# A change to a kernel

A Trainium2 kernel in raw Bass. Each change is traced through the code before it is run; then its result is given, and at the end why.

## The inputs

From the reference program:

~~~python
kernel_name = 'mk_vit_tower_d1_tok_img256_r4_731083'
~~~

The reference program's inputs, by name, type and shape:

~~~text
x: float32 [64, 1, 224, 224]
L0_tok_weight: float32 [1600, 64]
L0_tok_bias: float32 [64]
L0_attn_w_qkv: float32 [192, 64]
L0_attn_b_qkv: float32 [192]
L0_attn_w_proj: float32 [64, 64]
L0_attn_b_proj: float32 [64]
L0_attn_scale: float32 []
L0_attn_riem_scale: float32 []
L0_attn_grassman_scale: float32 []
L0_attn_bn_gamma: float32 [24]
L0_attn_bn_beta: float32 [24]
L0_attn_bn_mean: float32 [24]
L0_attn_bn_var: float32 [24]
L0_attn_conv_w: float32 [8, 24]
L0_attn_conv_b: float32 [8]
L0_ffn_router_w1: float32 [64, 32]
L0_ffn_router_b1: float32 [32]
L0_ffn_router_w2: float32 [32, 6]
L0_ffn_router_b2: float32 [6]
L0_ffn_expert_w1: float32 [6, 64, 64]
L0_ffn_expert_b1: float32 [6, 64]
L0_ffn_expert_w2: float32 [6, 64, 64]
L0_ffn_expert_b2: float32 [6, 64]
L0_ffn_expert_w3: float32 [6, 64, 64]
L0_ffn_expert_b3: float32 [6, 64]
~~~

## The kernel

This version passes the check below. Parts that the changes do not touch are left out, as marked.

~~~python
from contextlib import ExitStack
import concourse.bass as bass
from concourse import mybir
B, IMG = 64, 224
PH, PW, SH, SW = 64, 25, 64, 12
NH = (IMG - PH) // SH + 1
NW = (IMG - PW) // SW + 1
N = NH * NW
C, H = 64, 8
D = C // H
E, RH = 6, 32
EPS = 1e-5
PAIRS = B // 2
COLS = PAIRS * N
GROUPS = 4
GP = PAIRS // GROUPS
GN = GP * N
NC4 = 4
NI = 13
HI = H * NI
XW = SW * (NW - 1) + PW + 1
SP = GP // 2
SN = SP * N
# ... lines 24 to 26 left out
TT = 2 * N
T2 = PAIRS // 2
BP = PAIRS // 2
BT = T2 // 2
E1 = E + 1
ROUTE_LOGITS = 3
# ... lines 33 to 44 left out
COL, NCOLS = _columns()
# ... lines 46 to 49 left out
def vit_tower_kernel(nc, x, wpack, out):
# ... lines 51 to 53 left out
    AX = mybir.AxisListType.X
    ds = bass.ds
    with ExitStack() as ctx:
        def sb(name, shape):
            return ctx.enter_context(nc.sbuf_tensor(name, shape, f32))
        bank = [ctx.enter_context(nc.psum_tensor(f"bank{i}", [128, 512], f32)) for i in range(8)]
        W = sb("weights", [128, NCOLS])
        def w(name, rows=128):
            a, b = COL[name]
            return W[0:rows, a:b]
        def vec(name, rows=128, n=1):
            a = COL["vec"][0] + VEC[name]
            return W[0:rows, a:a + n]
        ident = w("ident")
        h_sb = sb("h", [128, COLS])
        q_sb = sb("q", [128, COLS + 4])
# ... lines 70 to 94 left out
        cgram = part(0, D * 32)
        atop = part(0, D * 32)
# ... lines 97 to 100 left out
        ik = part(0, 2 * D * D)
        prods = part(0, D // 2 * 4 * D * D)
        mmat = part(0, 4 * D * D)
        bdm = part(0, BP * 128)
        at[0] = 0
        h1 = [part(0, GN) for _ in range(2)]
        h2 = [part(0, 3 * GN) for _ in range(2)]
        hb = [part(0, GN) for _ in range(2)]
        osb = part(0, B // 2 * C)
        wout = [part(0, E1 * C) for _ in range(2)]
# ... lines 111 to 120 left out
        w7 = part(1, 2 * T2 * E1)
# ... lines 122 to 124 left out
        S = {n: ctx.enter_context(nc.semaphore(n)) for n in """
            w_embed w_rest pix0 pix1 pix2 pix3 pix4 pix5 pix6 pix7 shifted0 shifted1 embed gelu_done prep sqv
            xc_done sq_done cen_mm var_mm std_done rcp_done xn_done
            zero_kbd zero_vbd zero_tok zero_bdm pads
            q_mm k_mm q_done k_done kbd_k tok_tr v_mm qk_tok_done v_tok_done
            gram_mm gmask_done cgram_done atop_cp atop_mm g_mm aug_done elim pivots sqrt_done lu linv_done sel_mm
# ... lines 131 to 138 left out
        def gcols(g):
            return slice(g * GN, (g + 1) * GN)
# ... lines 141 to 220 left out
        def pairs(eng, step, lo, hi):
            assert (hi - lo) % 2 == 0 and lo % 2 == 0
            with eng.Fori(0, (hi - lo) // 2) as i:
                for u in range(2):
                    step(2 * i + (lo + u), u, True)
        @block.scalar
        def _(act):
            def squares_ln(g, tag=""):
                act.wait_ge(S[f"xc{tag}_done"], g + 1)
                if g >= 2:
                    act.wait_ge(S[f"var{tag}_mm"], g - 1)
                nc.scalar.activation(slot(sq, g), slot(xc, g), ACT.Square).then_inc(S[f"sq{tag}_done"], 1)
            def std_ln(g, first_bank, tag=""):
                act.wait_ge(S[f"var{tag}_mm"], g + 1)
                if g >= 2:
                    act.wait_ge(S[f"xn{tag}_done"], g - 1)
                nc.scalar.activation(slot(rstd, g), bank[first_bank + g % 2][:, 0:GN], ACT.Sqrt,
                                     bias=vec("eps")).then_inc(S[f"std{tag}_done"], 1)
# ... lines 239 to 246 left out
            def q_and_k(g):
# ... lines 248 to 251 left out
                nc.scalar.activation(k_sb[:, gcols(g)], bank[7][:, 0:GN], ACT.Identity,
                                     bias=vec("bk")).then_inc(S["k_done"], 1)
            def tokens(t):
# ... lines 255 to 257 left out
                nc.scalar.activation(qk_tok[t % 2][0:N, :], bank[t % 2][0:N, :], ACT.Copy).then_inc(S["qk_tok_done"], 1)
# ... lines 259 to 264 left out
            def pivot_roots(b):
                act.wait_ge(S["pivots"], b + 1)
                nc.scalar.activation(small[:, 32:64], small[:, 0:32], ACT.Sqrt).then_inc(S["sqrt_done"], 1)
            def grass_keys(b):
                for g in (2 * b, 2 * b + 1):
                    act.wait_ge(S["kp_mm"], g + 1)
# ... lines 271 to 277 stand in the diff
            shift(0)
            shift(1)
# ... lines 280 to 297 left out
            for t in range(BT):
                tokens(t)
# ... lines 300 to 314 stand in the diff
                for b in range(2):
                    act.wait_ge(S["dots"], 2 * s + (b + 1))
# ... lines 317 to 328 left out
            def heads_out(s):
                act.wait_ge(S["ot_s"], s + 1)
                nc.scalar.activation(n_sb[:, ds(s * N, N)], bank[5][:, 0:N], ACT.Identity,
                                     bias=vec("bv")).then_inc(S["o_done"], 1)
            def step(s, u, steady=False):
                if steady or 2 <= s < PAIRS + 2:
# ... lines 335 to 342 stand in the diff
                    nc.scalar.activation(slot(rh, g)[0:2 * RH], bank[6 + g % 2][0:2 * RH, 0:GN], ACT.Relu,
                                         bias=vec("br1", 2 * RH)).then_inc(S["rh_done"], 1)
            def router_logits(b):
                for g in (2 * b, 2 * b + 1):
                    act.wait_ge(S["lg_mm"], g + 1)
                    if g >= 2:
                        act.wait_ge(S["lt_mm"], 1)
                    nc.scalar.activation(slot(lg, g)[0:2 * E], bank[6 + g % 2][0:2 * E, 0:GN], ACT.Identity,
                                         bias=vec("br2", 2 * E)).then_inc(S["lg_done"], 1)
            def router_exp(b, k):
                act.wait_ge(S["route"], b * ROUTE_ALL + (ROUTE_LOGITS, ROUTE_TOP)[k])
                nc.scalar.activation(rt[(1, 5)[k]][0:TT, :], rt[(0, 4)[k]][0:TT, :], ACT.Exp).then_inc(S["route_exp"], 1)
            def weights_out(b):
                for g in (2 * b, 2 * b + 1):
                    act.wait_ge(S["wt_mm"], g + 1)
                    if g >= 2:
# ... lines 359 to 420 stand in the diff
            def link(ins, name):
                count[name] = count.get(name, 0) + 1
                ins.then_inc(S[name], 1)
                dve.wait_ge(S[name], count[name])
# ... lines 425 to 428 left out
            def center(g, first_bank, tag=""):
# ... lines 430 to 433 left out
                nc.vector.tensor_copy(slot(xc, g), bank[first_bank + g % 2][:, 0:GN]).then_inc(S[f"xc{tag}_done"], 1)
            def normalise_ln(g, dst, tag=""):
                dve.wait_ge(S[f"std{tag}_done"], g + 1)
                nc.vector.reciprocal(slot(rstd, g), slot(rstd, g)).then_inc(S[f"rcp{tag}_done"], 1)
                dve.wait_ge(S[f"rcp{tag}_done"], g + 1)
                nc.vector.tensor_tensor(dst[:, gcols(g)], slot(xc, g), slot(rstd, g), ALU.mult).then_inc(S[f"xn{tag}_done"], 1)
            def gram_blocks(t):
# ... lines 441 to 444 left out
                for half in range(2):
                    r = slice(64 * half, 64 * half + 64)
                    src = bank[6 + t % 2][r, :].rearrange("p (a c) -> p a c", a=4)[:, :, 64 * half:64 * half + 64]
                    nc.vector.tensor_tensor(gm[r], src.rearrange("p a (h d) -> p a h d", d=D),
                                            w("headmask")[r].unsqueeze(1).unsqueeze(3).to_broadcast([64, 4, H, D]),
                                            ALU.mult).then_inc(S["gmask_done"], 1)
                dve.wait_ge(S["gmask_done"], 2 * (t + 1))
                if t == BT:
                    dve.wait_ge(S["g_mm"], 1)
                c = 4 * (t % BT)
                nc.vector.tensor_reduce(cgram.rearrange("p (d a) -> p a d", d=D)[:, c:c + 4, :],
                                        gm.rearrange("p a h d -> p a d h"), AX, ALU.add).then_inc(S["cgram_done"], 1)
# ... lines 457 to 464 left out
            def qr_load(b):
                if b == 0:
                    dve.wait_ge(S["w_rest"], 16)
                nc.vector.tensor_copy(A[:, :, :, 2 * D:3 * D],
                                      w("eye8").rearrange("p (d c) -> p d c", d=D).unsqueeze(1)
# ... lines 470 to 479 stand in the diff
                link(nc.vector.reciprocal(rc, A[:, :, j, j]), "elim")
                link(nc.vector.tensor_tensor(lrow[:, :, 0:m], A[:, :, j, j + 1:D],
                                             rc.unsqueeze(2).to_broadcast([128, 4, m]), ALU.mult), "elim")
# ... lines 483 to 487 left out
            def qr_scale(b):
# ... lines 489 to 511 left out
            def signed_inverse(b):
                link(nc.vector.tensor_scalar(sg, small[:, 96:128], 1.0, None, ALU.add), "lu")
                if b == 1:
                    dve.wait_ge(S["sel_mm"], 1)
                nc.vector.tensor_tensor(linv.rearrange("p (h j c) -> p h j c", h=4, j=D), A[:, :, :, 2 * D:3 * D],
                                        sg.rearrange("p (h d) -> p h d", h=4).unsqueeze(3).to_broadcast([128, 4, D, D]),
                                        ALU.mult).then_inc(S["linv_done"], 1)
            def q_times_k(b):
                dve.wait_ge(S["sel_mm"], b + 1)
# ... lines 521 to 528 stand in the diff
                                            iqv[:, :, j, :].unsqueeze(3).to_broadcast([128, 4, D, D]),
                                            ikv[:, :, j, :].unsqueeze(2).to_broadcast([128, 4, D, D]),
                                            ALU.mult).then_inc(S["mstep"], 1)
                count["mstep"] += J
                dve.wait_ge(S["mstep"], count["mstep"])
                link(nc.vector.tensor_tensor(prods[:, 0:512], prods[:, 0:512], prods[:, 512:1024], ALU.add), "mstep")
                link(nc.vector.tensor_tensor(mmat.rearrange("p (c h a) -> p h c a", c=D, h=4),
                                             prods[:, 0:256].rearrange("p (h c a) -> p h c a", h=4, c=D),
                                             prods[:, 256:512].rearrange("p (h c a) -> p h c a", h=4, c=D),
                                             ALU.add), "mstep")
            def block_m(b):
                dve.wait_ge(S["z_mm"], b + 1)
# ... lines 541 to 547 stand in the diff
                        dst = bdm[r, g * GP * 128:(g + 1) * GP * 128].rearrange("p (a c) -> p a c", c=128)
                        nc.vector.tensor_tensor(dst[:, :, 64 * half:64 * half + 64].rearrange("p a (h c) -> p a h c", c=D),
                                                z[r, g * GP:(g + 1) * GP, :].unsqueeze(2).to_broadcast([64, GP, H, D]),
                                                w("headmask")[r].unsqueeze(1).unsqueeze(3).to_broadcast([64, GP, H, D]),
                                                ALU.mult).then_inc(S["bd_done"], 1)
# ... lines 553 to 576 left out
            for t in range(BT):
                gram_blocks(t)
# ... lines 579 to 599 stand in the diff
                dve.wait_ge(S["tr_s"], s + 1)
                if wait:
                    dve.wait_ge(S["av_s"], s - 1)
                nc.vector.tensor_copy(pts[u][0:64 + N, :].rearrange("p (h c i) -> p c h i", h=H, c=NC4),
                                      bank[3][0:64 + N, 0:NC4 * HI].rearrange("p (c h i) -> p c h i", c=NC4, h=H))\
                    .then_inc(S["pt_s"], 1)
            def row_max(s, u, wait):
# ... lines 607 to 610 left out
                nc.vector.reduce_max(rmax[u][0:HI, :], a, AX).then_inc(S["rmax_s"], 1)
                dve.wait_ge(S["rmax_s"], s + 1)
                nc.vector.tensor_scalar(rmaxc[u][0:HI, :], rmax[u][0:HI, :], cvec, None, ALU.add).then_inc(S["rmaxc_s"], 1)
                dve.wait_ge(S["rmaxc_s"], s + 1)
                nc.vector.scalar_tensor_tensor(tb[u][0:HI, :].rearrange("p (a n) -> p a n", n=N), a, cvec,
                                               rmaxc[u][0:HI, :].unsqueeze(2).to_broadcast([HI, 8, N]),
                                               ALU.add, ALU.subtract).then_inc(S["sub_s"], 1)
            def normalise(s, u, wait):
# ... lines 619 to 624 left out
                dve.wait_ge(S["rsum_s"], s + 1)
                nc.vector.tensor_tensor(on[u][0:NC4 * NI, :].rearrange("p (g h d) -> p g h d", g=2, h=H),
# ... lines 627 to 638 stand in the diff
                    nc.vector.scalar_tensor_tensor(k_sb[:, gcols(g)], bank[6 + g % 2][:, 0:GN], vec("bproj"),
                                                   h_sb[:, gcols(g)], ALU.add, ALU.add).then_inc(S["h_attn"], 1)
# ... lines 641 to 647 left out
            def route_logits(b):
                lt = bank[6][0:TT, 0:NR].rearrange("p (t e) -> p t e", e=E)
                dve.wait_ge(S["lt_mm"], b + 1)
                link_r(nc.vector.reduce_max(r1[0][0:TT, :], lt, AX))
# ... lines 652 to 667 stand in the diff
            def route_weights(b):
                link_r(nc.vector.tensor_scalar(rt[3][0:TT, :], rt[3][0:TT, :], 2.0, None, ALU.is_lt))
# ... lines 670 to 676 left out
                assert count["route"] == (b + 1) * ROUTE_ALL
            def bias_and_residual(g):
                dve.wait_ge(S["b3_mm"], g + 1)
# ... lines 680 to 703 stand in the diff
                        eliminate(2 * s + 1)
                elif s == 4:
                    qr_scale(1)
                elif s < 9:
                    signs(2 * (s - 5))
                    signs(2 * (s - 5) + 1)
                    if s == 8:
                        signed_inverse(1)
                elif s == 10:
# ... lines 713 to 755 stand in the diff
                pe.wait_ge(S["shifted0"], e + 1)
                pe.wait_ge(S["shifted1"], e + 1)
# ... lines 758 to 760 left out
                if g == 3:
                    pe.wait_ge(S["qk_tok_done"], BT)
                for v in range(WO):
                    for half in range(2):
                        src = pix[e % 4][half][:, :, 2 * v + half:2 * v + half + SW * (NW - 1) + 1:SW]
                        last = nc.tensor.matmul(bank[g % 2][64 * half:64 * half + 64, (e % 2) * SN:(e % 2 + 1) * SN],
                                                w("tok")[:, v * C:(v + 1) * C], src, start=(v == 0), stop=(v == WO - 1))
                last.then_inc(S["embed"], 1)
# ... lines 769 to 790 left out
            def tokens(t):
                if t >= 2:
                    pe.wait_ge(S["qk_tok_done"], t - 1)
                for a in range(2):
                    c = slice((2 * t + a) * N, (2 * t + a + 1) * N)
                    for k, src in enumerate((q_sb, k_sb)):
                        last = nc.tensor.transpose(bank[t % 2][0:N, (2 * a + k) * 128:(2 * a + k + 1) * 128], src[:, c], ident)
                last.then_inc(S["tok_tr"], 1)
                if t >= 2:
                    pe.wait_ge(S["v_tok_done"], 2 * (t - 1))
                for a in range(2):
                    c = slice((2 * t + a) * N, (2 * t + a + 1) * N)
                    for half in range(2):
                        last = nc.tensor.matmul(bank[2 + t % 2][64 * half:64 * half + N, a * C:(a + 1) * C],
                                                n_sb[:, c], w("wv_a" if half == 0 else "wv_b"), start=True, stop=True)
                last.then_inc(S["v_mm"], 1)
            def gram(t):
                pe.wait_ge(S["qk_tok_done"], t + 1)
                if t >= 2:
                    pe.wait_ge(S["gmask_done"], 2 * (t - 1))
                for a in range(4):
# ... lines 812 to 818 stand in the diff
                pe.wait_ge(S["xc_done"], 3 + b)
                for t in range(b * BT, (b + 1) * BT):
# ... lines 821 to 826 stand in the diff
                    for r0 in range(0, 128, 32):
                        last = nc.tensor.matmul(dst[r0:r0 + 32, n * 32:(n + 1) * 32], src[:, n * 32:(n + 1) * 32],
                                                ident[:, r0:r0 + 32], start=True, stop=True)
                return last
            def qr_operands(b):
# ... lines 832 to 859 stand in the diff
                for g in (2 * b, 2 * b + 1):
                    pe.wait_ge(S["bd_done"], 4 * b + 2 * (g % 2) + 2)
                    if g % 2 == 1:
                        pe.wait_ge(S["bd_done"], 4 * b + 4)
# ... lines 864 to 870 stand in the diff
            embed(0)
            embed(1)
# ... lines 873 to 890 left out
            pe.wait_ge(S["v_tok_done"], 2 * BT)
            center(3, 2, "gelu_done", h_sb)
            pe.wait_ge(S["aug_done"], 3)
# ... lines 894 to 896 left out
            pe.wait_ge(S["std_done"], 4)
            for k in range(3):
# ... lines 899 to 913 stand in the diff
                    if wait:
                        pe.wait_ge(S["sq3"], 4 * s - (2 - 2 * b))
                    for c in range(2):
                        ch = 2 * b + c
                        last = nc.tensor.matmul(bank[b][0:HI, c * 4 * N:(c + 1) * 4 * N],
                                                qbd[u][:, ch * HI:(ch + 1) * HI], KBD[:, ds(s * 4 * N, 4 * N)],
                                                start=True, stop=True)
                    last.then_inc(S["dots"], 1)
            def mixing(s, u, wait):
# ... lines 923 to 926 left out
                for k, src in enumerate((er[u][0:HI, 0:8 * N], r[:, :, 0, :], r[:, :, 1, :])):
                    last = nc.tensor.matmul(bank[2][0:HI, 0:8 * N], convw[0:HI, k * HI:(k + 1) * HI], src,
                                            start=(k == 0), stop=(k == 2))
                last.then_inc(S["mix"], 1)
            def transposes(s, u, wait):
# ... lines 932 to 937 left out
                last.then_inc(S["tr_s"], 1)
            def values(s, u, wait):
# ... lines 940 to 943 left out
                for h in range(H):
                    last = nc.tensor.matmul(bank[4][0:NC4 * NI, h * V9:(h + 1) * V9],
                                            pts[u][0:64 + N, h * NC4 * NI:(h + 1) * NC4 * NI],
                                            VBD[0:64 + N, ds(s * (H * V9) + h * V9, V9)], start=True, stop=True)
                last.then_inc(S["av_s"], 1)
            def out_transposes(s, u, wait):
                pe.wait_ge(S["on_s"], s + 1)
                if wait:
                    pe.wait_ge(S["o_done"], s)
                nc.tensor.transpose(bank[5][:, 0:96], on[u][:, :], ident[0:96, 0:96]).then_inc(S["ot_s"], 1)
# ... lines 954 to 967 stand in the diff
                    if b == 1:
                        pe.wait_ge(S["route"], ROUTE_LOGITS)
                    nc.tensor.matmul(bank[6 + g % 2][:, 0:GN], w("wproj"), n_sb[:, gcols(g)],
                                     start=True, stop=True).then_inc(S["proj_mm"], 1)
            def center2(b):
                pe.wait_ge(S["h_attn"], 2 * b + 2)
                for g in (2 * b, 2 * b + 1):
                    center(g, 6, "h_attn", k_sb, "2")
            def variance2(b):
                for g in (2 * b, 2 * b + 1):
                    if b == 1:
                        pe.wait_ge(S["hb_done"], g - 1)
                    pe.wait_ge(S["xc2_done"], g + 1)
                    variance(g, 6, "2")
            def router_hidden(b):
                for g in (2 * b, 2 * b + 1):
                    pe.wait_ge(S["xn2_done"], g + 1)
                    nc.tensor.matmul(bank[6 + g % 2][0:2 * RH, 0:GN], w("wr1"), q_sb[:, gcols(g)],
                                     start=True, stop=True).then_inc(S["rh_mm"], 1)
            def router_logits(b):
                for g in (2 * b, 2 * b + 1):
                    pe.wait_ge(S["rh_done"], g + 1)
                    nc.tensor.matmul(bank[6 + g % 2][0:2 * E, 0:GN], w("wr2", 2 * RH), slot(rh, g)[0:2 * RH],
                                     start=True, stop=True).then_inc(S["lg_mm"], 1)
            def router_transposes(b):
                pe.wait_ge(S["lg_done"], 2 * b + 2)
                for t in range(BT):
                    last = nc.tensor.transpose(bank[6][0:TT, t * 2 * E:(t + 1) * 2 * E], lg[0:2 * E, t * TT:(t + 1) * TT],
                                               ident[0:2 * E, 0:2 * E])
                last.then_inc(S["lt_mm"], 1)
            def route_weights(b):
                pe.wait_ge(S["route"], (b + 1) * ROUTE_ALL)
                if b == 0:
                    pe.wait_ge(S["xc2_done"], 4)
                for g in (2 * b, 2 * b + 1):
                    for t in range(4):
                        tt = 4 * g + t
                        last = nc.tensor.transpose(bank[6 + g % 2][0:2 * E1, t * TT:(t + 1) * TT],
                                                   w7[0:TT, tt * 2 * E1:(tt + 1) * 2 * E1], ident[0:TT, 0:TT])
                    last.then_inc(S["wt_mm"], 1)
            def routed_bias(g):
# ... lines 1009 to 1048 stand in the diff
            step(12, 0, True)
            m_to_columns(1)
            step(13, 1, True)
            grass_keys(1)
# ... lines 1053 to 1089 stand in the diff
        a, b = COL[name]
        return P[:, a:b]
# ... lines 1092 to 1119 left out
    for half in range(2):
# ... lines 1121 to 1160 left out
~~~

## The check

Each version is built for the chip and then run in the instruction-level simulator with its race detector on. The run must end, and the outputs must be finite and agree with the reference within bounds. A version can fail by a data race, a semaphore race, a deadlock, NaN or inf, wrong values, a read of memory that it has not written, or a refusal by the build. The simulator fills memory that was never written with NaN and refuses most reads of bytes that still belong to an earlier tile. The race detector takes semaphore waits and drains, with what follows from them, as order. Queue order serves between TensorE's matmuls and transposes, except in the row-tile case below; on another engine it does not order a compute instruction's write after an earlier compute instruction's read, whatever the distance. It also counts as data races, when nothing orders them, two engines on one PSUM bank and 32-partition quadrant, reads included; two matmuls from different row tiles of one tiling mode into one bank and quadrant; and two Pool instructions in which different Q7 cores both read or both write the same 16 partitions, the cores being counted from each operand's start partition. A wait on an engine's compute instruction covers its earlier compute instructions. Most reads of SBUF or PSUM bytes last written under another tensor's name are refused, padding included.

## Change 1, to the kernel above

~~~diff
--- before.py
+++ after.py
@@ -271,7 +271,7 @@
                     for half in range(2):
                         r = slice(64 * half, 64 * half + 64)
                         nc.scalar.activation(kbd[r, g * GP:(g + 1) * GP, half, 1, :],
-                                             bank[6 + g % 2][r, 0:GN].rearrange("p (a n) -> p a n", n=N),
+                                             bank[4 + 2 * b + g % 2][r, 0:GN].rearrange("p (a n) -> p a n", n=N),
                                              ACT.Copy).then_inc(S["kp_done"], 1)
             act.wait_ge(S["w_embed"], 16)
             nc.scalar.activation(mixc[0:HI, 0:3], vec("var_0", HI, 3), ACT.Sqrt, bias=vec("eps", HI)).then_inc(S["sqv"], 1)
@@ -300,15 +300,15 @@
                 if t == 2:
                     shift(7)
             q_and_k(2)
+            pivot_roots(0)
             gelu(3)
             squares_ln(3)
             std_ln(3, 4)
             q_and_k(3)
             for t in range(BT, T2):
                 tokens(t)
-                if t == BT + 1:
-                    pivot_roots(0)
-            grass_keys(0)
+                if t == BT + 6:
+                    grass_keys(0)
             def squares(s, u, wait):
                 if wait:
                     act.wait_ge(S["mix"], s - 1)
@@ -335,8 +335,8 @@
                     exponentials(s - 2, u, steady or s >= 4)
                 if steady or s < PAIRS:
                     squares(s, u, steady or s >= 2)
-                if steady or s >= 3:
-                    heads_out(s - 3)
+                if steady or s >= 4:
+                    heads_out(s - 4)
             def router_hidden(b):
                 for g in (2 * b, 2 * b + 1):
                     act.wait_ge(S["rh_mm"], g + 1)
@@ -359,62 +359,67 @@
                         act.wait_ge(S["b3_mm"], g - 1)
                     nc.scalar.activation(slot(wt, g)[0:2 * E1], bank[6 + g % 2][0:2 * E1, 0:GN],
                                          ACT.Copy).then_inc(S["wt_done"], 1)
-            def expert_layers(n):
-                for j in range(4):
-                    if j < 3:
-                        m = 3 * n + j
-                        act.wait_ge(S["l1"], m + 1)
-                        if m >= 2:
-                            act.wait_ge(S["l2"], m - 1)
-                        nc.scalar.activation(h1[m % 2], bank[m % 2][:, 0:GN], ACT.Relu,
-                                             bias=vec(f"b1_{j}")).then_inc(S["h1_done"], 1)
-                    if j >= 1:
-                        m = 3 * n + j - 1
-                        act.wait_ge(S["l2"], m + 1)
-                        if n >= 2:
-                            act.wait_ge(S["l3"], 4 * (n - 1))
-                        nc.scalar.activation(h2[n % 2][:, (j - 1) * GN:j * GN], bank[2 + m % 2][:, 0:GN], ACT.Relu,
-                                             bias=vec(f"b2_{j - 1}")).then_inc(S["h2_done"], 1)
-            for s in range(4):
+            def expert_part(n, j):
+                if j < 3:
+                    m = 3 * n + j
+                    act.wait_ge(S["l1"], m + 1)
+                    if m >= 2:
+                        act.wait_ge(S["l2"], m - 1)
+                    nc.scalar.activation(h1[m % 2], bank[m % 2][:, 0:GN], ACT.Relu,
+                                         bias=vec(f"b1_{j}")).then_inc(S["h1_done"], 1)
+                if j >= 1:
+                    m = 3 * n + j - 1
+                    act.wait_ge(S["l2"], m + 1)
+                    if n >= 2:
+                        act.wait_ge(S["l3"], 4 * (n - 1))
+                    nc.scalar.activation(h2[n % 2][:, (j - 1) * GN:j * GN], bank[2 + m % 2][:, 0:GN], ACT.Relu,
+                                         bias=vec(f"b2_{j - 1}")).then_inc(S["h2_done"], 1)
+            for s in range(6):
                 step(s, s % 2)
-            step(4, 0, True)
-            pivot_roots(1)
-            step(5, 1, True)
+                if s == 4:
+                    pivot_roots(1)
             pairs(act, step, 6, 14)
             grass_keys(1)
-            pairs(act, step, 14, 24)
-            for s in range(24, PAIRS + 3):
+            pairs(act, step, 14, 20)
+            for s in range(20, PAIRS + 4):
                 step(s, s % 2)
-                if s == 25:
+                if s == 21:
                     squares_ln(0, "2")
                     squares_ln(1, "2")
-                elif s == 26:
+                elif s == 22:
                     std_ln(0, 6, "2")
                     std_ln(1, 6, "2")
-                elif s == 28:
+                elif s == 24:
                     router_hidden(0)
+                elif s == 25:
+                    router_logits(0)
+                elif s == 27:
+                    router_exp(0, 0)
                 elif s == 29:
-                    router_logits(0)
+                    router_exp(0, 1)
                 elif s == 31:
-                    router_exp(0, 0)
-                elif s == 32:
-                    router_exp(0, 1)
-            expert_layers(0)
-            squares_ln(2, "2")
-            squares_ln(3, "2")
-            weights_out(0)
-            expert_layers(1)
-            std_ln(2, 6, "2")
-            std_ln(3, 6, "2")
-            router_hidden(1)
-            expert_layers(2)
-            router_logits(1)
-            router_exp(1, 0)
-            expert_layers(3)
-            router_exp(1, 1)
-            weights_out(1)
-            for n in range(4, 8):
-                expert_layers(n)
+                    weights_out(0)
+                elif s == PAIRS + 2:
+                    for j in range(4):
+                        expert_part(0, j)
+            for n in range(1, 8):
+                for j in range(4):
+                    expert_part(n, j)
+                    if (n, j) == (1, 1):
+                        squares_ln(2, "2")
+                        squares_ln(3, "2")
+                    elif (n, j) == (1, 3):
+                        std_ln(2, 6, "2")
+                        std_ln(3, 6, "2")
+                    elif (n, j) == (3, 1):
+                        router_hidden(1)
+                    elif (n, j) == (3, 2):
+                        router_logits(1)
+                if n == 4:
+                    router_exp(1, 0)
+                elif n == 5:
+                    router_exp(1, 1)
+                    weights_out(1)
         @block.vector
         def _(dve):
             count = {}
@@ -470,10 +475,10 @@
                                       .to_broadcast([128, 4, D, D])).then_inc(S["aug_done"], 1)
                 dve.wait_ge(S["atop_mm"], b + 1)
                 nc.vector.tensor_copy(A[:, :, :, D:2 * D],
-                                      bank[5][:, 0:256].rearrange("p (n h d) -> p h d n", n=D, h=4)).then_inc(S["aug_done"], 1)
+                                      bank[5 + 2 * b][:, 0:256].rearrange("p (n h d) -> p h d n", n=D, h=4)).then_inc(S["aug_done"], 1)
                 dve.wait_ge(S["g_mm"], b + 1)
                 nc.vector.tensor_copy(A[:, :, :, 0:D],
-                                      bank[4][:, 0:256].rearrange("p (n h d) -> p h d n", n=D, h=4)).then_inc(S["aug_done"], 1)
+                                      bank[4 + 2 * b][:, 0:256].rearrange("p (n h d) -> p h d n", n=D, h=4)).then_inc(S["aug_done"], 1)
                 dve.wait_ge(S["aug_done"], 3 * (b + 1))
             def eliminate(j):
                 m = D - 1 - j
@@ -521,8 +526,8 @@
                 if b == 1:
                     dve.wait_ge(S["z_mm"], 1)
                 J = D // 2
-                link(nc.vector.tensor_copy(ik, bank[6][:, 128:256]), "mstep")
-                iqv = bank[6][:, 0:128].rearrange("p (h j c) -> p h j c", h=4, j=J)
+                link(nc.vector.tensor_copy(ik, bank[4 + 2 * b][:, 128:256]), "mstep")
+                iqv = bank[4 + 2 * b][:, 0:128].rearrange("p (h j c) -> p h j c", h=4, j=J)
                 ikv = ik.rearrange("p (h j c) -> p h j c", h=4, j=J)
                 for j in range(J):
                     nc.vector.tensor_tensor(prods[:, j * 256:(j + 1) * 256].rearrange("p (h c a) -> p h c a", h=4, c=D),
@@ -541,7 +546,7 @@
                 dve.wait_ge(S["zero_bdm"], 1)
                 if b == 1:
                     dve.wait_ge(S["kp_mm"], 2)
-                z = bank[7][:, 0:D * BP].rearrange("p (c a) -> p a c", c=D)
+                z = bank[5 + 2 * b][:, 0:D * BP].rearrange("p (c a) -> p a c", c=D)
                 for g in range(2):
                     for half in range(2):
                         r = slice(64 * half, 64 * half + 64)
@@ -579,21 +584,24 @@
                 if t == 1:
                     shift(7)
             qr_load(0)
-            for j in range(D - 2):
+            for j in range(D - 1):
                 eliminate(j)
+            qr_scale(0)
+            signs(0)
             center(3, 2)
-            eliminate(D - 2)
+            signs(1)
             normalise_ln(3, n_sb)
-            qr_scale(0)
-            for j in range(D):
+            for j in range(2, D):
                 signs(j)
-                gram_blocks(BT + j)
-            signed_inverse(0)
             dve.wait_ge(S["cvec_mm"], 1)
             nc.vector.tensor_tensor(mixc[0:HI, 15:16], bank[4][0:HI, 508:509], vec("conv_b", HI), ALU.add).then_inc(S["cvec"], 1)
-            q_times_k(0)
-            block_m(0)
-            qr_load(1)
+            signed_inverse(0)
+            for t in range(BT, T2):
+                gram_blocks(t)
+                if t == BT + 1:
+                    q_times_k(0)
+                elif t == BT + 3:
+                    block_m(0)
             dve.wait_ge(S["cvec"], 1)
             cvec = mixc[0:HI, 15:16]
             def keys_out(s, u, wait):
@@ -627,12 +635,12 @@
                                         o[:, :, :, 0:D], rv.unsqueeze(3).to_broadcast([NC4 * NI, 2, H, D]),
                                         ALU.mult).then_inc(S["on_s"], 1)
             def step(s, u, steady=False):
-                if steady or 2 <= s < PAIRS + 2:
-                    keys_out(s - 2, u, steady or s >= 4)
+                if steady or 3 <= s < PAIRS + 3:
+                    keys_out(s - 3, 1 - u, steady or s >= 5)
                 if steady or 1 <= s < PAIRS + 1:
                     row_max(s - 1, 1 - u, steady or s >= 3)
-                if steady or 2 <= s < PAIRS + 2:
-                    normalise(s - 2, u, steady or s >= 4)
+                if steady or 3 <= s < PAIRS + 3:
+                    normalise(s - 3, 1 - u, steady or s >= 5)
             def residual(b):
                 for g in (2 * b, 2 * b + 1):
                     dve.wait_ge(S["proj_mm"], g + 1)
@@ -652,16 +660,22 @@
                 link_r(nc.vector.tensor_tensor(v3(rt[0]), lt, bc(r1[0]), ALU.subtract))
                 link_r(nc.vector.memset(rt[3][0:TT, :], 0.0))
                 assert count["route"] == b * ROUTE_ALL + ROUTE_LOGITS
-            def route_rank(b):
+            def route_rank(b, part):
+                if part == 1:
+                    return route_top(b)
                 dve.wait_ge(S["route_exp"], 2 * b + 1)
                 link_r(nc.vector.reduce_sum(r1[1][0:TT, :], v3(rt[1]), AX))
                 link_r(nc.vector.reciprocal(r1[1][0:TT, :], r1[1][0:TT, :]))
                 link_r(nc.vector.tensor_tensor(v3(rt[2]), v3(rt[1]), bc(r1[1]), ALU.mult))
-                for s in range(1, E):
+                rank_shifts(1, 3)
+            def rank_shifts(lo, hi):
+                for s in range(lo, hi):
                     link_r(nc.vector.tensor_tensor(ge[:, :, s:E], pv[:, :, 0:E - s], pv[:, :, s:E], ALU.is_ge))
                     link_r(nc.vector.tensor_tensor(rank[:, :, s:E], rank[:, :, s:E], ge[:, :, s:E], ALU.add))
                     link_r(nc.vector.scalar_tensor_tensor(rank[:, :, 0:E - s], rank[:, :, 0:E - s], 1.0,
                                                           ge[:, :, s:E], ALU.add, ALU.subtract))
+            def route_top(b):
+                rank_shifts(3, E)
                 link_r(nc.vector.reduce_max(r1[2][0:TT, :], pv, AX))
                 link_r(nc.vector.tensor_tensor(v3(rt[4]), pv, bc(r1[2]), ALU.subtract))
                 assert count["route"] == b * ROUTE_ALL + ROUTE_TOP
@@ -680,24 +694,25 @@
                 if g >= 2:
                     dve.wait_ge(S["l3"], 8 * (g - 1))
                 nc.vector.tensor_tensor(hb[g % 2], bank[6 + g % 2][:, 0:GN], k_sb[:, gcols(g)], ALU.add).then_inc(S["hb_done"], 1)
-            def combine(n):
+            def combine(i):
+                n, t = divmod(i, 4)
                 g, half = divmod(n, 2)
-                for t in range(4):
-                    i = 4 * n + t
-                    tile = half * T2 + 4 * g + t
-                    dve.wait_ge(S["l3"], i + 1)
-                    if i >= 2:
-                        dve.wait_ge(S["comb"], i - 1)
-                    col = ((4 * g + t) * 2 + half) * E1
-                    wo = wout[i % 2][0:TT, :].rearrange("p (e c) -> p e c", e=E1)
-                    nc.vector.tensor_tensor(wo, bank[4 + i % 2][0:TT, 0:E1 * C].rearrange("p (e c) -> p e c", e=E1),
-                                            w7[0:TT, col:col + E1].unsqueeze(2).to_broadcast([TT, E1, C]),
-                                            ALU.mult).then_inc(S["wout_done"], 1)
-                    dve.wait_ge(S["wout_done"], i + 1)
-                    nc.vector.tensor_reduce(osb[0:TT, tile * C:(tile + 1) * C], wo.rearrange("p e c -> p c e"),
-                                            AX, ALU.add).then_inc(S["comb"], 1)
+                tile = half * T2 + 4 * g + t
+                dve.wait_ge(S["l3"], i + 1)
+                if i >= 2:
+                    dve.wait_ge(S["comb"], i - 1)
+                col = ((4 * g + t) * 2 + half) * E1
+                wo = wout[i % 2][0:TT, :].rearrange("p (e c) -> p e c", e=E1)
+                nc.vector.tensor_tensor(wo, bank[4 + i % 2][0:TT, 0:E1 * C].rearrange("p (e c) -> p e c", e=E1),
+                                        w7[0:TT, col:col + E1].unsqueeze(2).to_broadcast([TT, E1, C]),
+                                        ALU.mult).then_inc(S["wout_done"], 1)
+                dve.wait_ge(S["wout_done"], i + 1)
+                nc.vector.tensor_reduce(osb[0:TT, tile * C:(tile + 1) * C], wo.rearrange("p e c -> p c e"),
+                                        AX, ALU.add).then_inc(S["comb"], 1)
             for s in range(14):
-                step(s, s % 2, s >= 4)
+                step(s, s % 2, s >= 6)
+                if s == 0:
+                    qr_load(1)
                 if s < 4:
                     eliminate(2 * s)
                     if s < 3:
@@ -713,43 +728,52 @@
                     q_times_k(1)
                 elif s == 12:
                     block_m(1)
-            pairs(dve, step, 14, 24)
-            for s in range(24, PAIRS + 2):
+            pairs(dve, step, 14, 20)
+            for s in range(20, PAIRS + 3):
                 step(s, s % 2)
-                if s == 24:
+                if s == 20:
                     residual(0)
-                elif s == 25:
+                elif s == 21:
                     center(0, 6, "2")
                     center(1, 6, "2")
+                elif s == 22:
+                    normalise_ln(0, q_sb, "2")
+                elif s == 23:
+                    normalise_ln(1, q_sb, "2")
+                elif s == 26:
+                    route_logits(0)
                 elif s == 27:
-                    normalise_ln(0, q_sb, "2")
-                    normalise_ln(1, q_sb, "2")
+                    route_rank(0, 0)
+                elif s == 28:
+                    route_rank(0, 1)
                 elif s == 30:
-                    route_logits(0)
-                elif s == 31:
-                    route_rank(0)
-                elif s == 33:
                     route_weights(0)
+                elif s == 32:
+                    bias_and_residual(0)
+                    bias_and_residual(1)
             residual(1)
+            for i in range(2):
+                combine(i)
             center(2, 6, "2")
             center(3, 6, "2")
-            bias_and_residual(0)
-            bias_and_residual(1)
+            for i in range(2, 4):
+                combine(i)
             normalise_ln(2, q_sb, "2")
             normalise_ln(3, q_sb, "2")
-            combine(0)
-            combine(1)
+            for i in range(4, 12):
+                combine(i)
             route_logits(1)
-            route_rank(1)
+            for i in range(12, 14):
+                combine(i)
+            route_rank(1, 0)
+            for i in range(14, 16):
+                combine(i)
+            route_rank(1, 1)
             route_weights(1)
-            combine(2)
             bias_and_residual(2)
-            combine(3)
-            combine(4)
             bias_and_residual(3)
-            combine(5)
-            combine(6)
-            combine(7)
+            for i in range(16, 32):
+                combine(i)
         @block.tensor
         def _(pe):
             def embed(e):
@@ -812,7 +836,7 @@
                     blk = qk_tok[t % 2][:, a * 128:(a + 1) * 128]
                     last = nc.tensor.matmul(bank[6 + t % 2][:, a * 128:(a + 1) * 128], blk, blk, start=True, stop=True)
                 last.then_inc(S["gram_mm"], 1)
-            def tokens_and_grams(b):
+            def tokens_and_grams(b, between={}):
                 pe.wait_ge(S["q_done"], 2 * b + 2)
                 pe.wait_ge(S["k_done"], 2 * b + 2)
                 pe.wait_ge(S["gelu_done"], 3 + b)
@@ -821,6 +845,8 @@
                     tokens(t)
                     if t > b * BT:
                         gram(t - 1)
+                    if t in between:
+                        between[t](0)
                 gram((b + 1) * BT - 1)
             def to_rows(dst, src):
                 for n in range(D):
@@ -832,28 +858,24 @@
                 pe.wait_ge(S["atop_cp"], 2 * b + 2)
                 pe.wait_ge(S["std_done"], 3 + b)
                 if b == 1:
-                    pe.wait_ge(S["aug_done"], 3)
-                    pe.wait_ge(S["cvec"], 1)
-                to_rows(bank[5], atop).then_inc(S["atop_mm"], 1)
+                    pe.wait_ge(S["gmask_done"], 2 * T2)
+                to_rows(bank[5 + 2 * b], atop).then_inc(S["atop_mm"], 1)
                 pe.wait_ge(S["cgram_done"], (b + 1) * BT)
-                to_rows(bank[4], cgram).then_inc(S["g_mm"], 1)
+                to_rows(bank[4 + 2 * b], cgram).then_inc(S["g_mm"], 1)
             def select_q_and_k(b):
                 pe.wait_ge(S["linv_done"], b + 1)
-                if b == 0:
-                    pe.wait_ge(S["gmask_done"], 2 * T2)
+                pe.wait_ge(S["cvec"], 1)
                 li = linv.rearrange("p (h r) -> p h r", h=4)
                 for k in range(2):
                     for jh in range(2):
-                        last = nc.tensor.matmul(bank[6][64 * jh:64 * jh + 64, k * 128:(k + 1) * 128], ident[:, k:128:2],
+                        last = nc.tensor.matmul(bank[4 + 2 * b][64 * jh:64 * jh + 64, k * 128:(k + 1) * 128], ident[:, k:128:2],
                                                 li[:, :, jh * 32:(jh + 1) * 32], start=True, stop=True)
                 last.then_inc(S["sel_mm"], 1)
             def m_to_columns(b):
                 pe.wait_ge(S["mstep"], (D // 2 + 3) * (b + 1))
-                if b == 1:
-                    pe.wait_ge(S["kp_done"], 4)
                 for c in range(D):
                     for i in range(4):
-                        last = nc.tensor.matmul(bank[7][32 * i:32 * i + 32, c * BP:(c + 1) * BP], mmat[:, c * 32:(c + 1) * 32],
+                        last = nc.tensor.matmul(bank[5 + 2 * b][32 * i:32 * i + 32, c * BP:(c + 1) * BP], mmat[:, c * 32:(c + 1) * 32],
                                                 w("eye64")[:, BP * i:BP * (i + 1)], start=True, stop=True)
                 last.then_inc(S["z_mm"], 1)
             def grass_keys(b):
@@ -864,7 +886,7 @@
                     for a in range(GP):
                         p = g * GP + a
                         i = (g % 2) * GP + a
-                        last = nc.tensor.matmul(bank[6 + g % 2][:, a * N:(a + 1) * N], bdm[:, i * 128:(i + 1) * 128],
+                        last = nc.tensor.matmul(bank[4 + 2 * b + g % 2][:, a * N:(a + 1) * N], bdm[:, i * 128:(i + 1) * 128],
                                                 k_sb[:, p * N:(p + 1) * N], start=True, stop=True)
                     last.then_inc(S["kp_mm"], 1)
             pe.wait_ge(S["w_embed"], 16)
@@ -899,15 +921,11 @@
                 last = nc.tensor.matmul(bank[4][0:HI, 508:509], w("conv", HI)[:, k * HI:(k + 1) * HI], mixc[0:HI, k:k + 1],
                                         start=(k == 0), stop=(k == 2))
             last.then_inc(S["cvec_mm"], 1)
-            tokens_and_grams(1)
-            select_q_and_k(0)
-            qr_operands(1)
-            m_to_columns(0)
-            grass_keys(0)
+            tokens_and_grams(1, {BT + 2: select_q_and_k, BT + 4: m_to_columns, BT + 6: grass_keys})
             pe.wait_ge(S["kp_done"], 4)
             pe.wait_ge(S["kbd_k"], 2 * GROUPS)
-            pe.wait_ge(S["aug_done"], 6)
             pe.wait_ge(S["v_tok_done"], 2 * T2)
+            pe.wait_ge(S["qk_tok_done"], T2)
             def all_dots(s, u, wait):
                 pe.wait_ge(S["qbd_ready"], s + 1)
                 for b in range(2):
@@ -954,14 +972,14 @@
             def step(s, u, steady=False):
                 if steady or s < PAIRS:
                     all_dots(s, u, steady or s >= 1)
-                if steady or 2 <= s < PAIRS + 2:
-                    transposes(s - 2, u, steady or s >= 3)
+                if steady or 3 <= s < PAIRS + 3:
+                    transposes(s - 3, 1 - u, steady or s >= 4)
                 if steady or 1 <= s < PAIRS + 1:
                     mixing(s - 1, 1 - u, steady or s >= 2)
-                if steady or 2 <= s < PAIRS + 2:
-                    values(s - 2, u, steady or s >= 3)
-                if steady or s >= 3:
-                    out_transposes(s - 3, 1 - u, steady or s >= 4)
+                if steady or 3 <= s < PAIRS + 3:
+                    values(s - 3, 1 - u, steady or s >= 4)
+                if steady or s >= 4:
+                    out_transposes(s - 4, u, steady or s >= 5)
             def project(b):
                 pe.wait_ge(S["o_done"], (b + 1) * BP)
                 for g in (2 * b, 2 * b + 1):
@@ -1009,40 +1027,41 @@
                 pe.wait_ge(S["wt_done"], g + 1)
                 nc.tensor.matmul(bank[6 + g % 2][:, 0:GN], w("b3", 2 * E1), slot(wt, g)[0:2 * E1],
                                  start=True, stop=True).then_inc(S["b3_mm"], 1)
-            def expert_layers(n):
+            def expert_part(n, j):
                 g, half = divmod(n, 2)
-                for j in range(4):
-                    if j < 3:
-                        m = 3 * n + j
-                        if m >= 2:
-                            pe.wait_ge(S["h1_done"], m - 1)
-                        col = COL["w1"][0] + (3 * half + j) * 128
-                        nc.tensor.matmul(bank[m % 2][:, 0:GN], W[:, col:col + 128], q_sb[:, gcols(g)],
-                                         start=True, stop=True).then_inc(S["l1"], 1)
-                    if j >= 1:
-                        m = 3 * n + j - 1
-                        pe.wait_ge(S["h1_done"], m + 1)
-                        if m >= 2:
-                            pe.wait_ge(S["h2_done"], m - 1)
-                        nc.tensor.matmul(bank[2 + m % 2][:, 0:GN], w("w2")[:, (j - 1) * 128:j * 128], h1[m % 2],
-                                         start=True, stop=True).then_inc(S["l2"], 1)
-            def third_layer(n):
+                if j < 3:
+                    m = 3 * n + j
+                    if m >= 2:
+                        pe.wait_ge(S["h1_done"], m - 1)
+                    col = COL["w1"][0] + (3 * half + j) * 128
+                    nc.tensor.matmul(bank[m % 2][:, 0:GN], W[:, col:col + 128], q_sb[:, gcols(g)],
+                                     start=True, stop=True).then_inc(S["l1"], 1)
+                if j >= 1:
+                    m = 3 * n + j - 1
+                    pe.wait_ge(S["h1_done"], m + 1)
+                    if m >= 2:
+                        pe.wait_ge(S["h2_done"], m - 1)
+                    nc.tensor.matmul(bank[2 + m % 2][:, 0:GN], w("w2")[:, (j - 1) * 128:j * 128], h1[m % 2],
+                                     start=True, stop=True).then_inc(S["l2"], 1)
+            def third_layer(i):
+                n, t = divmod(i, 4)
                 g, half = divmod(n, 2)
-                pe.wait_ge(S["h2_done"], 3 * (n + 1))
-                pe.wait_ge(S["hb_done"], g + 1)
-                for t in range(4):
-                    i = 4 * n + t
-                    bk = bank[4 + i % 2]
-                    if i >= 2:
-                        pe.wait_ge(S["wout_done"], i - 1)
-                    for j in range(3):
-                        nc.tensor.matmul(bk[0:TT, j * 128:(j + 1) * 128], h2[n % 2][:, j * GN + t * TT:j * GN + (t + 1) * TT],
-                                         w("w3")[:, j * 128:(j + 1) * 128], start=True, stop=True)
-                    nc.tensor.matmul(bk[0:TT, 384:448], hb[g % 2][:, t * TT:(t + 1) * TT],
-                                     ident[:, 64 * half:64 * half + 64], start=True, stop=True).then_inc(S["l3"], 1)
-            for s in range(4):
+                if t == 0:
+                    pe.wait_ge(S["h2_done"], 3 * (n + 1))
+                    pe.wait_ge(S["hb_done"], g + 1)
+                bk = bank[4 + i % 2]
+                if i >= 2:
+                    pe.wait_ge(S["wout_done"], i - 1)
+                for j in range(3):
+                    nc.tensor.matmul(bk[0:TT, j * 128:(j + 1) * 128], h2[n % 2][:, j * GN + t * TT:j * GN + (t + 1) * TT],
+                                     w("w3")[:, j * 128:(j + 1) * 128], start=True, stop=True)
+                nc.tensor.matmul(bk[0:TT, 384:448], hb[g % 2][:, t * TT:(t + 1) * TT],
+                                 ident[:, 64 * half:64 * half + 64], start=True, stop=True).then_inc(S["l3"], 1)
+            step(0, 0)
+            qr_operands(1)
+            for s in range(1, 6):
                 step(s, s % 2)
-            pairs(pe, step, 4, 10)
+            pairs(pe, step, 6, 10)
             step(10, 0, True)
             select_q_and_k(1)
             step(11, 1, True)
@@ -1053,37 +1072,43 @@
             step(14, 0, True)
             step(15, 1, True)
             pe.wait_ge(S["kp_done"], 8)
-            pairs(pe, step, 16, 24)
-            after = {24: project, 25: center2, 26: variance2, 28: router_hidden, 29: router_logits, 30: router_transposes}
-            for s in range(24, PAIRS + 3):
+            pairs(pe, step, 16, 20)
+            after = {20: project, 21: center2, 22: variance2, 24: router_hidden, 25: router_logits, 26: router_transposes,
+                     31: route_weights}
+            for s in range(20, PAIRS + 4):
                 step(s, s % 2)
                 if s in after:
                     after[s](0)
+                elif s == 32:
+                    routed_bias(0)
+                    routed_bias(1)
+                elif s == PAIRS + 2:
+                    for j in range(4):
+                        expert_part(0, j)
             project(1)
-            expert_layers(0)
-            center2(1)
-            route_weights(0)
-            routed_bias(0)
-            routed_bias(1)
-            expert_layers(1)
-            variance2(1)
-            third_layer(0)
-            router_hidden(1)
-            expert_layers(2)
-            router_logits(1)
-            third_layer(1)
-            router_transposes(1)
-            expert_layers(3)
-            third_layer(2)
+            between = {(1, 1): center2, (1, 3): variance2, (3, 1): router_hidden, (3, 2): router_logits,
+                       (3, 3): router_transposes}
+            for n in range(1, 5):
+                for j in range(4):
+                    expert_part(n, j)
+                    third_layer(4 * (n - 1) + j)
+                    if (n, j) in between:
+                        between[n, j](1)
+            for j in range(4):
+                expert_part(5, j)
             route_weights(1)
             routed_bias(2)
             routed_bias(3)
-            expert_layers(4)
-            third_layer(3)
-            for n in range(5, 8):
-                expert_layers(n)
-                third_layer(n - 1)
-            third_layer(7)
+            for n in range(6, 8):
+                third_layer(4 * (n - 2))
+                third_layer(4 * (n - 2) + 1)
+                expert_part(n, 0)
+                third_layer(4 * (n - 2) + 2)
+                third_layer(4 * (n - 2) + 3)
+                for j in range(1, 4):
+                    expert_part(n, j)
+            for i in range(24, 32):
+                third_layer(i)
 def _pack(np, f):
     P = np.zeros((128, NCOLS), np.float32)
     def at(name):
~~~

### Trace

1. The hunks, in order.
   - ACT `grass_keys` reads `bank[4 + 2*b + g%2]`.
   - ACT moves `pivot_roots(0)` up, and moves `grass_keys(0)` to after `tokens(BT+6)`.
   - ACT `heads_out` lags by 4 instead of 3.
   - ACT splits `expert_layers` into `expert_part(n, j)` and moves the router calls of batch 0 into steps 21 to 34.
   - DVE `qr_load`, `q_times_k` and `block_m` use banks 4 to 7 through `2*b`.
   - DVE puts the whole first elimination before the grams, with `q_times_k(0)` and `block_m(0)` between gram blocks.
   - DVE `keys_out` and `normalise` lag by 3. `route_rank` is cut in two, `combine` becomes one tile per call, and the tail is reordered.
   - PE `tokens_and_grams` takes a `between` table. `qr_operands`, `select_q_and_k` and `m_to_columns` change banks and waits.
   - PE steps lag by 3 and 4. `after` gains `31: route_weights`, `routed_bias` runs at 32 and `expert_part(0, j)` at 34, and the tail is interleaved.

2. Constants. NH = 3, NW = 17, N = 51; PAIRS = 32, GP = 8, GN = 408; BT = 8, T2 = 16, BP = 16. One bank holds 512 fp32, so 408 columns fit.

3. Does the interleaved gram phase block? At t = 10 PE has issued `gram(9)`, which needs `gmask_done` 16, that is blocks 0 to 7. Then `select_q_and_k(0)` waits `linv_done` 1 and `cvec` 1, and DVE does both before `gram_blocks(8)`. DVE runs blocks 8 and 9, then `q_times_k(0)` waits `sel_mm` 1, which PE has issued. At t = 12 `gram(11)` needs `gmask_done` 20, which is block 9. `m_to_columns(0)` needs `mstep` 7, and the links give 1 + 4 + 2 = 7. DVE runs blocks 10 and 11, then `block_m(0)` waits `z_mm` 1. At t = 14 `gram(13)` needs 24, which is block 11, issued before `block_m`. `grass_keys` then needs `bd_done` 2 and 4. The chain advances on both queues.

4. Do banks 4 and 5 conflict in that phase? Tokens use 0 to 3 and grams 6 and 7. Bank 4 last held the cvec column, read by DVE under `cvec`, and select waits for `cvec`. Bank 5 held the g = 3 variance, covered by `pe.wait_ge(S["std_done"], 4)`, and the atop rows, covered by `aug_done` 3. `grass_keys` for g = 1 writes bank 5 only after `bd_done` 4, so the z reads are over. ACT's reads of kp precede the PE's `kp_done` 4 wait. No conflict stands here.

5. Does `qr_operands(1)`, now after `step(0, 0)`, meet DVE correctly? It writes banks 7 and 6 after `gmask_done` 2*T2 = 32, the last gram read. DVE runs `step(0)`, which has no mixing work, then `qr_load(1)`, waiting `atop_mm` 2 and `g_mm` 2. PE's `step(0)` needs only `qbd_ready` 1. That closes, apart from the Pool and other lines left out.

6. Step lags. At s = 20 PE does dots(20), transposes(17), mixing(19), values(17) and out_transposes(16). DVE does keys_out(17), row_max(19), normalise(17), and ACT does heads_out(16). `values(17)` needs keys_out(17), which precedes row_max on DVE and needs transposes(17), first of those two on PE. The parity `1 - u` belongs to s - 3. `out_transposes(16)` needs `on_s` 17, from DVE step 19. The order is consistent.

7. Batch 0 of the router, by semaphore.
   - `project(0)` at 20 needs `o_done` 16, reached by ACT heads_out(15) at 19.
   - `residual(0)` at DVE 20 gives `h_attn` 2. `center2(0)` and DVE `center(0)`, `center(1)` at 21 raise `xc2_done` to 2.
   - Variance at 22, `normalise_ln` at 22 and 23, `router_hidden` at 24, logits at 25 and transposes at 26 follow.
   - `route_logits` at 26 makes `route` 3, then `router_exp(0, 0)` at 27. `route_rank` covers shifts 1 to 2 at 27 and 3 to 5 at 28, the same set as before. `router_exp(0, 1)` is at 29 and `route_weights(0)` on DVE at 30. Nothing waits on a later step so far.

8. PE at s = 31 now calls `route_weights(0)`. Its printed body, outside every hunk, reads `pe.wait_ge(S["route"], (b + 1) * ROUTE_ALL)` and then `if b == 0: pe.wait_ge(S["xc2_done"], 4)`. The hunk offsets on either side of it are both +18, so the body is unchanged. Can `xc2_done` be 4 at this point?

9. The increment is `nc.vector.tensor_copy(slot(xc, g), ...).then_inc(S[f"xc{tag}_done"], 1)`, one per `center(g, 6, "2")`. At step 21 DVE makes two, for g = 0 and 1. The other two are `center(2, 6, "2")` and `center(3, 6, "2")`, placed after the loop to `PAIRS + 3`, after `residual(1)` and after `combine(0)` and `combine(1)`. So while PE stands at 31 the value is 2.

10. Could DVE reach those centers without PE? `residual(1)` first waits `proj_mm` 3, and `proj_mm` stands at 2 from `project(0)`. `project(1)` is issued by PE after its loop to `PAIRS + 4`, behind the blocked wait. `combine(0)` also needs `l3` 1 from a later `third_layer(0)`. DVE stops even sooner: its step 32 needs mixing(31), which PE issues in step 32. ACT then starves for dots or ot. In the old order PE ran `center2(1)` immediately before `route_weights(0)`, and DVE centered 2 and 3 without needing its output, so the wait could be met there.

11. Remaining places, briefly. `expert_part(0, j)` at s = 34 takes banks 0 to 3. values(31) in that same step waits for `keys_out`, so bank 3 has been read, and mixing's reads precede transposes(31). Whether `h1`, `h2` and `hb`, carved from offset 0 by `at[0] = 0`, overlap live loop buffers depends on lines left out. These places lie beyond the block at 31.

12. Forecast. The gram interleaving closes on its waits. The certain fault is a cycle: PE at step 31 waits for `xc2_done` 4, whose third increment follows `residual(1)`, whose `proj_mm` 3 is issued by the same PE queue after step 35. It holds on every schedule, and no race found in the printed lines precedes it. The run is expected to hang.

Verdict before the run: it deadlocks (chance of passing: 3 in 100).

### Result

The version deadlocked.

~~~text
DeadlockException: Deadlock detected!
simulate(): machine quiescent with 23 timeline(s) still parked — deadlock:
  core 0 I-107: parked on SemWait { wait: SyncWait { sync_type: semaphore, id: 198, ant_name: Some("comb"), wait_mode: sem_ge_imm, wait_value: Some(4), wait_reg: None }, receive_overhead_ns: 0 }
  core 0 I-1932: parked on SemWait { wait: SyncWait { sync_type: semaphore, id: 165, ant_name: Some("tr_s"), wait_mode: sem_ge_imm, wait_value: Some(30), wait_reg: None }, receive_overhead_ns: 11 }
  core 0 I-4125: parked on SemWait { wait: SyncWait { sync_type: semaphore, id: 174, ant_name: Some("xc2_done"), wait_mode: sem_ge_imm, wait_value: Some(4), wait_reg: None }, receive_overhead_ns: 29 }
  core 0 I-4558: parked on SemWait { wait: SyncWait { sync_type: semaphore, id: 96, ant_name: Some("barrier_Pool_Activation_PE_DVE_SP_gather"), wait_mode: sem_ge_imm, wait_value: Some(4), wait_reg: None }, receive_overhead_ns: 8 }
[cut]
~~~

## Trying a fix

Steps 8 to 10 found this. I-4125, `xc2_done` 4, is `route_weights(0)` on PE at step 31; I-1932, `tr_s` 30, is DVE's `keys_out(29)` at step 32. `31: route_weights` outran `center2(1)`, whose banks the wait guarded. The obsolete wait must go; the printed message is cut.

~~~diff
--- before.py
+++ after.py
@@ -1016,6 +1016,4 @@
             def route_weights(b):
                 pe.wait_ge(S["route"], (b + 1) * ROUTE_ALL)
-                if b == 0:
-                    pe.wait_ge(S["xc2_done"], 4)
                 for g in (2 * b, 2 * b + 1):
                     for t in range(4):
~~~

`lg_done` 2 covers bank 7 and `route` at ROUTE_ALL covers bank 6, so the transposes at step 31 need no center wait. `project(1)` follows `on_s` 32, hence both early `bias_and_residual` reads. The printed tail's counts close in order. The remaining risk is aliasing in left-out allocations: `hb` at step 32 and `h1`, `h2` at step 34 may overlap live loop buffers. Chance of passing: 77 in 100.

The patched version passed the check.

The check found nothing else that depended on the removed wait: the call at step 31, `routed_bias` at 32 and the early `expert_part(0, j)` all pass. The aliasing that the forecast feared did not show in the check; the patched version was not run on a chip. The patch cures the fault and gives up no overlap and no part of the change. No other printed wait has the same slip.

## Why change 1 failed

A semaphore wait can be met only by increments whose producers do not themselves need something queued behind the wait; the code's own queue orders decide this. Before the change `project(1)` and `center2(1)` preceded `route_weights(0)`, so DVE could center g = 2 and 3 without its output, and the count of 4 showed that banks 6 and 7 had been read.

With `center2(1)` behind the call, that read no longer exists to be guarded. `project(1)` becomes the first overwriter of banks 6 and 7 after `routed_bias`, and it is held through `o_done` 32. A chip would hang too: the Trainium skill's page on debugging hangs lists unsatisfiable semaphore waits.

The trace in hindsight. Steps 8 to 10 decided it, and the counts 2, 4 and `proj_mm` 3 hold.

Step 1 is loose in "moves the router calls of batch 0 into steps 21 to 34": ACT's run from 21 to 31, and 34 holds `expert_part(0, j)`. Step 10's "ACT then starves for dots or ot" is false: PE has issued all dots by step 31, and ACT likely stops in `weights_out(0)`, right after its step 31, on `wt_mm` 1, which the blocked `route_weights(0)` would raise.

Step 6's "`values(17)` needs keys_out(17)" and step 11's bank 3 claim rest on left-out lines. No race in `project(1)` lay behind the hang: its `o_done` 32 follows from `on_s` 32, which DVE raises in its step 34, after `bias_and_residual(0)` and `bias_and_residual(1)` at 32 have read banks 6 and 7. The gram interleaving of steps 3 to 5 stands in the patched version.

To carry over. When calls on one engine's queue change order, recheck every wait in their unchanged bodies against the increments that can exist by then, and whether their producers need something queued behind the wait. Check also what holds back the new first overwriter of each bank.
